# A change to a kernel

A Trainium2 kernel in raw Bass. Each change is traced through the code before it is run; then its result is given, and at the end why.

## The inputs

The reference program's inputs, by name, type and shape:

~~~text
L0_attn_x: float32 [4, 1024, 128]
L0_attn_Wq: float32 [128, 128]
L0_attn_bq: float32 [128]
L0_attn_Wk: float32 [128, 128]
L0_attn_bk: float32 [128]
L0_attn_Wv: float32 [128, 128]
L0_attn_bv: float32 [128]
L0_attn_Wo: float32 [128, 128]
L0_attn_bo: float32 [128]
L0_attn_rel_key: float32 [256, 8]
L0_ffn_w1_w: float32 [512, 128]
L0_ffn_w1_s: float32 [512]
L0_ffn_w2_w: float32 [512, 128]
L0_ffn_w2_s: float32 [512]
L0_ffn_h1_w: float32 [512, 512]
L0_ffn_h1_s: float32 [512]
L0_ffn_h2_w: float32 [512, 512]
L0_ffn_h2_s: float32 [512]
L0_ffn_w3_w: float32 [128, 512]
L0_ffn_w3_s: float32 [128]
~~~

## The kernel

This version passes the check below. Parts that the changes do not touch are left out, as marked.

~~~python
import concourse.bass as bass
from concourse import mybir
from contextlib import ExitStack
F32 = mybir.dt.float32
F32R = mybir.dt.float32r
BF16 = mybir.dt.bfloat16
ALU = mybir.AluOpType
ACT = mybir.ActivationFunctionType
AX = mybir.AxisListType
B, S, E = 4, 1024, 128
HD, H = 8, 16
P = 256
HID = 512
TOK = B * S
BLK = 128
NB = S // BLK
HG = 4
UNITS = B * H // HG
PARTS = 3
ROWS = PARTS * PARTS * HD
# ... lines 21 to 23 left out
MASKED = -1.0e30
GROUPS = [(0,), (1, 7), (2, 6), (3, 5), (4,)]
NG = len(GROUPS)
STEPS = NG * HG
RCH = 16
CHUNKS = 2 * BLK // RCH
HALF = CHUNKS // 2
QB = HG * NB
BG = H // HG
UNIT_QK = PARTS * HD * HG * S
KINDS = 3
BIASCOLS = QB * KINDS * BLK
# ... lines 36 to 46 stand in the diff
        build(nc, ctx, x, Wq, bq, Wk, bk, Wv, bv, Wo, bo, rel, w1, s1, w2, s2, h1, sh1, h2, sh2, w3, s3, out)
def build(nc, ctx, x, Wq, bq, Wk, bk, Wv, bv, Wo, bo, rel, w1, s1, w2, s2, h1, sh1, h2, sh2, w3, s3, out):
    def sb(name, shape, dt=F32, where=ctx):
        return where.enter_context(nc.sbuf_tensor(name, shape, dt))
    def ps(name, shape, where=ctx):
        return where.enter_context(nc.psum_tensor(name, shape, F32))
    def sem(name):
        return ctx.enter_context(nc.semaphore(name))
    q_dram = nc.dram_tensor("q_dram", [UNITS, PARTS, HD, HG, S], BF16, kind="Internal")
    k_dram = nc.dram_tensor("k_dram", [UNITS, HD, PARTS, HG, S], BF16, kind="Internal")
    m_dram = nc.dram_tensor("m_dram", [UNITS, PARTS, HG, S], BF16, kind="Internal")
    v_dram = nc.dram_tensor("v_dram", [B, BG, 128, NB, HG, 32], F32, kind="Internal")
    g_dram = nc.dram_tensor("g_dram", [HD, PARTS, P], BF16, kind="Internal")
# ... lines 60 to 62 left out
    o_all = sb("o_all", [128, UNITS * NB * 32])
# ... lines 64 to 70 left out
    rel_p = sb("rel_p", [HD, PARTS, P], BF16, one)
# ... lines 72 to 81 left out
    q_parts, k_parts = (sb(n, [128, PARTS, S], BF16, one) for n in ("q_parts", "k_parts"))
# ... lines 83 to 86 left out
    m_parts = sb("m_parts", [H, PARTS, S], BF16, one)
# ... lines 88 to 101 left out
    s_tr = sem("s_tr")
    s_xT = sem("s_xT")
    s_q, s_k, s_v = sem("s_q"), sem("s_k"), sem("s_v")
    s_qf, s_kf = sem("s_qf"), sem("s_kf")
    s_part = sem("s_part")
    s_hi = sem("s_hi")
    s_vst = sem("s_vst")
    s_qst, s_kst, s_mst, s_vout = sem("s_qst"), sem("s_kst"), sem("s_mst"), sem("s_vout")
    s_u = sem("s_u")
    LNS = 5
    PRT = 14
    with nc.Block() as block:
        @block.sync
        def _(sp):
# ... lines 116 to 118 left out
                             (r0_c[:, :], ap(rel.tensor, 0, [[0, H], [1, HD], [1, 1]])),
                             (bv_b[:, :, :], ap(bv.tensor, 0, [[0, 128], [0, NB], [1, 128]])),
                             (rel_t[:, :], ap(rel.tensor, 0, [[1, HD], [HD, P]]))):
                sp.dma_start(dst, src).then_inc(s_par, 16)
            sp.dma_start(xin[:, :, :], ap(x.tensor, 0, [[E, 128], [128 * E, NB], [1, E]])).then_inc(s_xin, 16)
            sp.wait_ge(s_gs, 8)
            sp.dma_start(g_dram.ap(), rel_p[:, :, :]).then_inc(s_gst, 16)
            sp.dma_start(gx_dram.ap(), gx[:, :]).then_inc(s_gst, 16)
            sp.wait_ge(s_gst, 32)
            sp.dma_start(g_ext[:, :], ap(gx_dram, 0, [[0, H], [2, HD], [1, 2]])).then_inc(s_gld, 16)
            sp.wait_ge(s_pool, 1)
            sp.dma_start(rel_w[0:ROWS, 0:P], ap(g_dram, 0, [[0, PARTS], [P, HD * PARTS], [1, P]])).then_inc(s_rw, 16)
# ... lines 131 to 137 stand in the diff
                sp.wait_ge(s_vst, b + 1)
                for g in range(BG):
                    sp.dma_start(ap(v_dram, b * (128 * NB * H * 32) + g * (128 * NB * HG * 32),
                                    [[NB * HG * 32, 128], [HG * 32, NB], [1, HG * 32]]),
                                 v_st[:, :, g * HG:(g + 1) * HG, :].rearrange("p n h d -> p n (h d)")).then_inc(s_vout, 16)
                sp.wait_ge(s_part, b * PRT + 9)
                for g in range(BG):
                    rows = slice(g * HG * HD, (g + 1) * HG * HD)
                    for part in range(PARTS):
                        sp.dma_start(ap(q_dram, b * (BG * UNIT_QK) + g * UNIT_QK + part * (HD * HG * S),
                                        [[S, HG], [HG * S, HD], [1, S]]), q_parts[rows, part, :]).then_inc(s_qst, 16)
                        sp.dma_start(ap(k_dram, b * (BG * UNIT_QK) + g * UNIT_QK + part * (HG * S),
                                        [[S, HG], [PARTS * HG * S, HD], [1, S]]), k_parts[rows, part, :]).then_inc(s_kst, 16)
                sp.wait_ge(s_part, b * PRT + PRT)
# ... lines 152 to 157 stand in the diff
            sp.wait_ge(s_kst, 16 * PARTS * BG * B)
            sp.wait_ge(s_mst, 16 * BG * B)
        @block.gpsimd
        def _(pool):
            def step(ins, n):
                ins.then_inc(s_pool, 1)
                pool.wait_ge(s_pool, n)
            step(nc.gpsimd.memset(rel_w[64:KROWS, :], 0.0), 1)
            step(nc.gpsimd.memset(ident[:, :], 0.0), 2)
            step(nc.gpsimd.memset(hmask[:, :], 1.0), 3)
            step(nc.gpsimd.memset(v_st[:, :, :, HD:32], 0.0), 4)
            step(nc.gpsimd.affine_select(out=ident[:, :], in_=ident[:, :], compare_op=ALU.not_equal, fill=1.0,
# ... lines 170 to 176 left out
        def _(dve):
            dve.wait_ge(s_par, 8 * 16)
            nc.vector.tensor_tensor(kb_c[:, :], bk_c[:, :], r0_c[:, :], ALU.add).then_inc(s_gs, 1)
            nc.vector.tensor_scalar(rel_s[:, :], rel_t[:, :], rel_t[:, 0:1], None, ALU.subtract).then_inc(s_gs, 1)
            dve.wait_ge(s_gs, 2)
            nc.vector.tensor_reduce(out=gx[:, 0:1], in_=rel_s[:, :], op=ALU.max, axis=AX.X).then_inc(s_gs, 1)
            nc.vector.tensor_reduce(out=gx[:, 1:2], in_=rel_s[:, :], op=ALU.min, axis=AX.X).then_inc(s_gs, 1)
            nc.vector.tensor_copy(rel_p[:, 0, :], rel_s[:, :]).then_inc(s_gs, 1)
            dve.wait_ge(s_gs, 5)
            nc.vector.tensor_tensor(rel_r[:, :], rel_s[:, :], rel_p[:, 0, :], ALU.subtract).then_inc(s_gs, 1)
            dve.wait_ge(s_gs, 6)
            nc.vector.tensor_copy(rel_p[:, 1, :], rel_r[:, :]).then_inc(s_gs, 1)
            dve.wait_ge(s_gs, 7)
# ... lines 190 to 196 stand in the diff
                    dve.wait_ge(s_part, b * PRT + k)
                dve.wait_ge(s_xin, b * 16 + 16)
                for t in range(NB):
                    last = nc.vector.bn_stats(stats[:, t, :], xin[:, t, :])
                last.then_inc(s_ln, 1)
                wait_alone(dve, s_ln, b * LNS + 1, s_alone)
                for t in range(NB):
                    last = nc.vector.bn_aggr(mv[:, t, :], stats[:, t, :])
                last.then_inc(s_ln, 1)
                ln_wait(2)
                nc.vector.tensor_scalar(var_e[:, :], mv[:, :, 1], EPS, None, ALU.add).then_inc(s_ln, 1)
                dve.wait_ge(s_std, b + 1)
                nc.vector.reciprocal(rstd[:, :], std[:, :]).then_inc(s_ln, 1)
                ln_wait(4)
# ... lines 211 to 217 stand in the diff
                last.then_inc(s_xh, 1)
                dve.wait_ge(s_kf, b + 1)
                nc.vector.tensor_reduce(out=k_ext[:, 0:1], in_=kf[:, :], op=ALU.max, axis=AX.X).then_inc(s_part, 1)
                nc.vector.tensor_reduce(out=k_ext[:, 1:2], in_=kf[:, :], op=ALU.min, axis=AX.X).then_inc(s_part, 1)
                dve.wait_ge(s_qf, b + 1)
                nc.vector.tensor_scalar(q_pos[:, :], qf[:, :], 0.0, None, ALU.max).then_inc(s_part, 1)
                nc.vector.tensor_scalar(q_neg[:, :], qf[:, :], 0.0, None, ALU.min).then_inc(s_part, 1)
                part_wait(2)
                nc.vector.tensor_tensor(k_ext[:, :], k_ext[:, :], g_ext[:, :], ALU.add).then_inc(s_part, 1)
                part_wait(5)
                for e in range(2):
# ... lines 229 to 235 stand in the diff
                nc.vector.tensor_tensor(q_rest[:, :], qf[:, :], q_parts[:, 0, :], ALU.subtract).then_inc(s_part, 1)
                nc.vector.tensor_tensor(k_rest[:, :], kf[:, :], k_parts[:, 0, :], ALU.subtract).then_inc(s_part, 1)
                dve.wait_ge(s_hi, b * 6 + 4)
# ... lines 239 to 245 stand in the diff
                part_wait(11)
                nc.vector.tensor_copy(m_parts[:, 1, :], m_rest[:, :]).then_inc(s_part, 1)
                part_wait(12)
# ... lines 249 to 273 stand in the diff
                nc.scalar.activation(k_parts[:, 0, :], kf[:, :], ACT.Identity).then_inc(s_hi, 1)
                act.wait_ge(s_part, b * PRT + 7)
                nc.scalar.activation(q_parts[:, 1, :], q_rest[:, :], ACT.Identity).then_inc(s_hi, 1)
                act.wait_ge(s_part, b * PRT + 8)
                nc.scalar.activation(k_parts[:, 1, :], k_rest[:, :], ACT.Identity).then_inc(s_hi, 1)
                for j in range(2):
                    act.wait_ge(s_u, b * 2 + j + 1)
# ... lines 281 to 309 stand in the diff
                last.then_inc(s_v, 1)
                pe.wait_ge(s_part, b * PRT + 6)
                for j in range(2):
# ... lines 313 to 318 stand in the diff
    q_sb = [sb(f"q_sb{p}", [KROWS, HG * S], BF16, two) for p in range(2)]
    k_sb = [sb(f"k_sb{p}", [KROWS, HG * S], BF16, two) for p in range(2)]
    v_sb = [sb(f"v_sb{p}", [128, NB, HG * 32], F32, two) for p in range(2)]
    bias = [sb(f"bias{p}", [128, BIASCOLS + 512], F32, two) for p in range(2)]
    probs = [sb(f"probs{p}", [128, HG, 1024], F32, two) for p in range(2)]
    o_raw = sb("o_raw", [128, S], F32, two)
    o_rcp = sb("o_rcp", [128, QB], F32, two)
    ptwo = ExitStack()
    p_s = [ps(f"p_s{p}", [128, 1024], ptwo) for p in range(2)]
    p_o = ps("p_o", [128, S], ptwo)
    p_b = [ps(f"p_b{p}", [128, 512], ptwo) for p in range(2)]
# ... lines 330 to 344 left out
    t_otr = sem("t_otr")
    t_rcp = sem("t_rcp")
    t_o = sem("t_o")
# ... lines 348 to 371 left out
    with nc.Block() as block:
        @block.sync
        def _(sp):
            def load_qk(u, p):
                sp.dma_start(q_sb[p][0:ROWS, :], ap(q_dram, u * UNIT_QK,
                             [[HG * S, PARTS * HD], [0, PARTS], [1, HG * S]])).then_inc(t_q[p], 16)
                sp.dma_start(q_sb[p][ROWS:ROWS + PARTS, :], ap(m_dram, u * (HG * PARTS * S),
                             [[HG * S, PARTS], [1, HG * S]])).then_inc(t_q[p], 16)
                sp.dma_start(k_sb[p][0:ROWS, :], ap(k_dram, u * UNIT_QK,
                             [[0, PARTS], [HG * S, PARTS * HD], [1, HG * S]])).then_inc(t_k[p], 16)
# ... lines 382 to 388 left out
            with sp.Fori(0, UNITS // 2 - 1) as i:
# ... lines 390 to 395 left out
        def _(pool):
# ... lines 397 to 411 left out
            with pool.Fori(0, UNITS // 2 - 1) as i:
# ... lines 413 to 416 left out
            for c in range(HALF):
                masks(((UNITS - 1) * NDVE + dve_count(c), (UNITS - 1) * HALF + c + 1), 1, c)
        @block.tensor
        def _(pe):
            def scores(T, p, s, first=False):
                g, h = divmod(s, HG)
                if not first:
# ... lines 424 to 433 left out
            def relative(before, p, c, first=False):
                if not first:
# ... lines 436 to 456 left out
                j, c, i, end = pieces[piece]
                for h in range(HG):
                    last = nc.tensor.matmul(p_o[32 * h:32 * h + 32, i:end], v_sb[p][:, j, h * 32:(h + 1) * 32],
                                            probs[(p + g) % 2][:, h, c:c + end - i],
                                            start=(j == 0), stop=(j == (3 if end <= 512 else 4)))
                if piece == len(pieces) - 1:
                    last.then_inc(t_pv, 1)
            def unit(u, p, last_unit):
                T0 = u * STEPS
                for s in range(HG, STEPS):
                    g, h = divmod(s, HG)
# ... lines 468 to 474 stand in the diff
                        c = s - HG
                        if c == 0:
                            pe.wait_ge(t_q[1 - p], 2 * loads_next(u, p))
                        relative(copies((u + 1) * NDVE, (u + 1) * len(ACT_CH), c), 1 - p, c)
                if last_unit:
                    values(T0 + STEPS, p, NG - 1, 0)
                else:
                    pe.wait_ge(t_k[1 - p], loads_next(u, p))
                    for s in range(HG):
                        scores(T0 + STEPS + s, 1 - p, s)
                        if s == 1:
                            values(T0 + STEPS, p, NG - 1, 0)
                pe.wait_ge(t_oraw, u + 1)
                for n in range(NB):
                    last = nc.tensor.transpose(p_o[:, n * BLK:(n + 1) * BLK], o_raw[:, n * BLK:(n + 1) * BLK], ident[:, :])
                last.then_inc(t_otr, 1)
            turn = [None]
            def loads(u, p):
                return turn[0] * 16 + 16
            def loads_next(u, p):
                return turn[0] * 16 + 16 + 16 * p
            pe.wait_ge(t_q[0], 32)
            for c in range(CHUNKS):
                relative(copies(0, 0, c) if c >= 2 else None, 0, c, first=c < 2)
# ... lines 499 to 505 stand in the diff
            turn[0] = UNITS // 2 - 1
            unit(UNITS - 2, 0, False)
            unit(UNITS - 1, 1, True)
        @block.vector
        def _(dve):
            def add(T, p, s):
                g, h = divmod(s, HG)
                dve.wait_ge(t_s, T + 1)
                for j, col, n in tile_cols(g):
                    nb = min(KINDS, n)
                    start = h * (NB * KINDS * BLK) + j * (KINDS * BLK)
# ... lines 517 to 528 left out
            def unit(u, p, last_unit):
                for s in range(HG, STEPS):
                    add(u * STEPS + s, p, s)
                    c = s - HG
                    if not last_unit and c not in ACT_CH:
                        copy_bank((u + 1) * CHUNKS + c + 1, 1 - p, c)
                if not last_unit:
                    ready(u + 1)
                    for s in range(HG):
                        add((u + 1) * STEPS + s, 1 - p, s)
                dve.wait_ge(t_otr, u + 1)
                o_t = p_o[:, :].rearrange("p (q d) -> p q d", d=32)
                nc.vector.reciprocal(o_rcp[:, :], o_t[:, :, HD]).then_inc(t_rcp, 1)
                dve.wait_ge(t_rcp, u + 1)
                dst = o_all[:, bass.ds(u * (QB * HD), QB * HD)]
                nc.vector.tensor_tensor(dst.rearrange("p (q d) -> p q d", d=HD), o_t[:, :, 0:HD],
                                        o_rcp[:, :].unsqueeze(2).broadcast_to([128, QB, HD]), ALU.mult).then_inc(t_o, 1)
            for c in range(CHUNKS):
                if c not in ACT_CH:
                    copy_bank(c + 1, 0, c)
# ... lines 549 to 555 stand in the diff
            unit(UNITS - 1, 1, True)
        @block.scalar
        def _(act):
            def exps(u, p, s):
                g, h = divmod(s, HG)
                act.wait_ge(t_add, u * STEPS + s + 1)
                width = sum(n for _, _, n in tile_cols(g)) * BLK
                nc.scalar.activation(probs[(p + g) % 2][:, h, 0:width], p_s[s % 2][:, 0:width], ACT.Exp,
                                     scale=SCALE).then_inc(t_exp, 1)
            def copy_bank(n, buf, c):
                act.wait_ge(t_bmm, n)
                nc.scalar.activation(bias_q(buf, 1, c), p_b[c % 2][:, :].rearrange("p (r q) -> p q r", q=QB),
                                     ACT.Copy).then_inc(t_beva, 1)
# ... lines 569 to 575 stand in the diff
                    if not last_unit and c in ACT_CH:
                        copy_bank((u + 1) * CHUNKS + c + 1, 1 - p, c)
                if not last_unit:
                    act.wait_ge(t_pv, u * NG + NG - 1)
# ... lines 580 to 586 stand in the diff
                    exps(u + 1, 1 - p, 3)
            for c in sorted(ACT_CH):
# ... lines 589 to 595 stand in the diff
            unit(UNITS - 1, 1, True)
    ptwo.close()
    two.close()
    stage3(nc, ctx, sb, ps, sem, ident, o_all, x, Wo, bo, w1, s1, w2, s2, h1, sh1, h2, sh2, w3, s3, out)
def stage3(nc, ctx, sb, ps, sem, ident, o_all, x, Wo, bo, w1, s1, w2, s2, h1, sh1, h2, sh2, w3, s3, out):
    wo_sb = sb("wo_sb", [128, 128])
    bo_b = sb("bo_b", [128, NB, 128])
    s1_c, s2_c, sh1_c, sh2_c = (sb(n, [128, HC]) for n in ("s1_c", "s2_c", "sh1_c", "sh2_c"))
    s3_c = sb("s3_c", [128, 1])
    WEIGHTS = [("w1", w1, HC, E), ("w2", w2, HC, E), ("h1", h1, HC, HID), ("h2", h2, HC, HID), ("w3", w3, 1, HID)]
    wnat = [sb(f"{n}_nat", [128, rows, cols]) for n, _, rows, cols in WEIGHTS]
# ... lines 607 to 630 left out
    a_tr = sem("a_tr")
    a_oT = sem("a_oT")
    a_y = sem("a_y")
    a_ln = sem("a_ln")
    a_sd = sem("a_sd")
    a_keep = sem("a_keep")
    a_xtr = sem("a_xtr")
    a_hi, a_lo = sem("a_hi"), sem("a_lo")
    LNS = 14
    wbanks = []
    for w, (_, _, rows, cols) in enumerate(WEIGHTS):
        for k in range(cols // 128):
            wbanks.append((w, k, rows))
    with nc.Block() as block:
        @block.sync
        def _(sp):
            loads = [(wo_sb[:, :], Wo), (bo_b[:, :, :], ap(bo.tensor, 0, [[0, 128], [0, NB], [1, 128]])),
                     (s3_c[:, :], s3.rearrange("(p a) -> p a", a=1))]
            loads += [(d[:, :], ap(v.tensor, 0, [[1, 128], [128, HC]]))
                      for d, v in ((s1_c, s1), (s2_c, s2), (sh1_c, sh1), (sh2_c, sh2))]
# ... lines 651 to 659 stand in the diff
            for n, (w, k, rows) in enumerate(wbanks):
                if n >= 4:
                    pe.wait_ge(a_whi, n - 3)
                    pe.wait_ge(a_wlo, n - 3)
                for r in range(rows):
# ... lines 665 to 673 stand in the diff
                pe.wait_ge(a_oT, b + 1)
                for t in range(NB):
                    last = nc.tensor.matmul(p_y[:, t * 128:(t + 1) * 128], oT[:, t * 128:(t + 1) * 128], wo_sb[:, :],
                                            start=True, stop=True)
                last.then_inc(a_y, 1)
                pe.wait_ge(a_ln, b * LNS + 14)
# ... lines 680 to 697 stand in the diff
                act.wait_ge(a_ln, b * LNS + 8)
                nc.scalar.activation(x1_all[:, bass.ds(b * S, S)], x1c[:, :, :].rearrange("p n e -> p (n e)"),
                                     ACT.Copy).then_inc(a_keep, 1)
                act.wait_ge(a_ln, b * LNS + 11)
# ... lines 702 to 707 stand in the diff
                dve.wait_ge(a_whi, n + 1)
# ... lines 709 to 715 stand in the diff
                def norm(src, k, sd):
                    for t in range(NB):
                        last = nc.vector.bn_stats(st3[:, t, :], src[:, t, :])
                    last.then_inc(a_ln, 1)
                    wait_alone(dve, a_ln, b * LNS + k + 1, a_alone)
                    for t in range(NB):
                        last = nc.vector.bn_aggr(mv3[:, t, :], st3[:, t, :])
                    step(last, k + 2)
                    nc.vector.tensor_scalar(ve3[:, :], mv3[:, :, 1], EPS, None, ALU.add).then_inc(a_ln, 1)
                    dve.wait_ge(a_sd, b * 2 + sd)
                    step(nc.vector.reciprocal(rs3[:, :], sd3[:, :]), k + 4)
# ... lines 727 to 733 stand in the diff
                for t in range(NB):
                    last = nc.vector.tensor_scalar(y[:, t, :], y[:, t, :], rs3[:, t:t + 1], nm3[:, t:t + 1],
# ... lines 736 to 742 stand in the diff
                    last = nc.vector.tensor_scalar(y[:, t, :], x1c[:, t, :], rs3[:, t:t + 1], nm3[:, t:t + 1],
                                                   ALU.mult, ALU.add)
                last.then_inc(a_ln, 1)
# ... lines 746 to 751 stand in the diff
    prod = sb("prod", [128, HC, FC])
    hid_hi = [sb(f"hid{k}_hi", [128, HC, FC], F32R) for k in range(2)]
    hid_lo = [sb(f"hid{k}_lo", [128, HC, FC], F32R) for k in range(2)]
    zT = sb("zT", [128, FC])
    NT = FC // 128
    st4 = sb("st4", [128, NT, 6])
    mv4 = sb("mv4", [128, NT, 2])
    ve4, sd4, rs4, nm4 = (sb(n, [128, NT]) for n in ("ve4", "sd4", "rs4", "nm4"))
    yn = sb("yn", [128, NT, 128])
    res = sb("res", [128, NT, 128])
    p_z = [ps(f"p_z{k}", [128, FC]) for k in range(6)]
    p_t = ps("p_t", [128, FC])
    f_alone = sem("f_alone")
    f_z = sem("f_z")
    f_act = sem("f_act")
    f_mul = sem("f_mul")
    f_hi = sem("f_hi")
    f_lo = sem("f_lo")
    f_zT = sem("f_zT")
    f_tr = sem("f_tr")
    f_ln = sem("f_ln")
    f_sd = sem("f_sd")
    f_out = sem("f_out")
    ZT = 4 * HC + 1
    FLN = 6
# ... lines 777 to 790 stand in the diff
                    n = len(hi)
                    for k in range(n):
                        nc.tensor.matmul(bank[:, :], whi[w][:, k, cols], hi[k], start=(k == 0), stop=False)
                        nc.tensor.matmul(bank[:, :], whi[w][:, k, cols], lo[k], start=False, stop=False)
                        last = nc.tensor.matmul(bank[:, :], wlo[w][:, k, cols], hi[k], start=False, stop=(k == n - 1))
                    last.then_inc(f_z, 1)
                xin_hi, xin_lo = [x1T_hi[:, bass.ds(c * FC, FC)]], [x1T_lo[:, bass.ds(c * FC, FC)]]
                for o in range(HC):
# ... lines 799 to 828 stand in the diff
                    for o in range(HC):
                        tile = (2 + l) * HC + o
                        act.wait_ge(f_z, c * ZT + tile + 1)
                        nc.scalar.activation(act_f[:, o, :], p_z[tile % 6][:, :], ACT.Gelu,
                                             scale=sc[:, o:o + 1]).then_inc(f_act, 1)
                act.wait_ge(f_z, c * ZT + ZT)
# ... lines 835 to 855 stand in the diff
                    dve.wait_ge(f_mul, c * HC + o + 1)
# ... lines 857 to 863 stand in the diff
                    last = nc.vector.bn_stats(st4[:, t, :], p_t[:, t * 128:(t + 1) * 128])
                last.then_inc(f_ln, 1)
                wait_alone(dve, f_ln, c * FLN + 1, f_alone)
                for t in range(NT):
                    last = nc.vector.bn_aggr(mv4[:, t, :], st4[:, t, :])
                step(last, 2)
                nc.vector.tensor_scalar(ve4[:, :], mv4[:, :, 1], EPS, None, ALU.add).then_inc(f_ln, 1)
                dve.wait_ge(f_sd, c + 1)
                step(nc.vector.reciprocal(rs4[:, :], sd4[:, :]), 4)
                for t in range(NT):
# ... lines 874 to 883 stand in the diff
def kernel(**inputs):
    import numpy as _np
    import concourse.bacc as _bacc
    from concourse import mybir as _mybir
    from concourse.bass_utils import run_bass_kernel_spmd as _run
    nc = _bacc.Bacc("TRN2", target_bir_lowering=False, num_devices=1)
    arrays, args = {}, []
    for name in _INS:
        a = _np.ascontiguousarray(inputs[name])
        arrays[f"in_{name}_dram"] = a
        args.append(nc.dram_tensor(f"in_{name}_dram", a.shape, _mybir.dt.from_np(a.dtype), kind="ExternalInput").ap())
    args.append(nc.dram_tensor("out_dram", (B, S, E), _mybir.dt.float32, kind="ExternalOutput").ap())
# ... lines 896 to 898 left out
~~~

## The check

Each version is built for the chip and then run in the instruction-level simulator with its race detector on. The run must end, and the outputs must be finite and agree with the reference within bounds. A version can fail by a data race, a semaphore race, a deadlock, NaN or inf, wrong values, a read of memory that it has not written, or a refusal by the build. The simulator fills memory that was never written with NaN and refuses most reads of bytes that still belong to an earlier tile.

## Change 1, to the kernel above

~~~diff
--- before.py
+++ after.py
@@ -36,11 +36,17 @@
 FC = 512
 NFC = TOK // FC
 HC = HID // 128
+def is_first(u):
+    return isinstance(u, int) and u == 0
 def ap(handle, offset, dims):
     return bass.AP(handle, offset, dims)
 def wait_alone(eng, sem, value, passed):
     eng.wait_ge(sem, value)
     eng.sem_inc(passed, 1)
+def turns(eng, n, body):
+    body(0, True)
+    with eng.Fori(1, n) as i:
+        body(i, False)
 def attention_ffn(nc, x, Wq, bq, Wk, bk, Wv, bv, Wo, bo, rel, w1, s1, w2, s2, h1, sh1, h2, sh2, w3, s3, out):
     with ExitStack() as ctx:
         ctx.enter_context(nc.allow_non_contiguous_dma(reason="small parameters"))
@@ -131,7 +137,7 @@
             sp.dma_start(rel_w[0:ROWS, P:P + BLK],
                          ap(g_dram, 0, [[0, PARTS], [P, HD * PARTS], [1, BLK]])).then_inc(s_rw, 16)
             sp.wait_ge(s_rw, 32)
-            with sp.Fori(0, B) as b:
+            def batch(b, first):
                 sp.wait_ge(s_xh, b + 1)
                 nxt = (b + 1) % B
                 sp.dma_start(xin[:, :, :], ap(x.tensor, nxt * (S * E), [[E, 128], [128 * E, NB], [1, E]])).then_inc(s_xin, 16)
@@ -152,6 +158,7 @@
                 for g in range(BG):
                     sp.dma_start(ap(m_dram, b * (H * PARTS * S) + g * (HG * PARTS * S), [[S, HG], [HG * S, PARTS], [1, S]]),
                                  m_parts[g * HG:(g + 1) * HG, :, :]).then_inc(s_mst, 16)
+            turns(sp, B, batch)
             sp.wait_ge(s_xin, 16 * (B + 1))
             sp.wait_ge(s_vout, 16 * (BG) * B)
             sp.wait_ge(s_qst, 16 * PARTS * BG * B)
@@ -190,7 +197,7 @@
             nc.vector.tensor_tensor(rel_p[:, 2, :], rel_r[:, :], rel_p[:, 1, :], ALU.subtract).then_inc(s_gs, 1)
             dve.wait_ge(s_gld, 16)
             dve.wait_ge(s_pool, 8)
-            with dve.Fori(0, B) as b:
+            def batch(b, first):
                 def ln_wait(k):
                     dve.wait_ge(s_ln, b * LNS + k)
                 def part_wait(k):
@@ -211,7 +218,8 @@
                 nc.vector.scalar_tensor_tensor(out=nmr[:, :], in0=mv[:, :, 0], scalar=-1.0, in1=rstd[:, :],
                                                op0=ALU.mult, op1=ALU.mult).then_inc(s_ln, 1)
                 ln_wait(5)
-                dve.wait_ge(s_tr, b * 2)
+                if not first:
+                    dve.wait_ge(s_tr, b * 2)
                 for t in range(NB):
                     last = nc.vector.tensor_scalar(xh[:, t, :], xin[:, t, :], rstd[:, t:t + 1], nmr[:, t:t + 1],
                                                    ALU.mult, ALU.add)
@@ -229,7 +237,8 @@
                     last = nc.vector.tensor_scalar(k_sel[:, e, :], hmask[:, :], k_ext[:, e:e + 1], None, ALU.mult)
                 last.then_inc(s_part, 1)
                 dve.wait_ge(s_v, b + 1)
-                dve.wait_ge(s_vout, b * (16 * BG))
+                if not first:
+                    dve.wait_ge(s_vout, b * (16 * BG))
                 nc.vector.tensor_tensor(v_st[:, :, :, 0:HD], p_v[:, :].rearrange("p (n h d) -> p n h d", n=NB, h=H),
                                         bv_b[:, :, :].rearrange("p n (h d) -> p n h d", h=H), ALU.add).then_inc(s_vst, 1)
                 dve.wait_ge(s_hi, b * 6 + 2)
@@ -239,7 +248,8 @@
                 nc.vector.tensor_tensor(q_parts[:, 2, :], q_rest[:, :], q_parts[:, 1, :], ALU.subtract)
                 nc.vector.tensor_tensor(k_parts[:, 2, :], k_rest[:, :], k_parts[:, 1, :], ALU.subtract).then_inc(s_part, 1)
                 dve.wait_ge(s_hi, b * 6 + 6)
-                dve.wait_ge(s_mst, b * (16 * BG))
+                if not first:
+                    dve.wait_ge(s_mst, b * (16 * BG))
                 nc.vector.tensor_copy(m_parts[:, 0, :], m_neg[:, :]).then_inc(s_part, 1)
                 part_wait(10)
                 nc.vector.tensor_tensor(m_rest[:, :], m_neg[:, :], m_parts[:, 0, :], ALU.subtract).then_inc(s_part, 1)
@@ -249,25 +259,30 @@
                 nc.vector.tensor_tensor(m_rest[:, :], m_rest[:, :], m_parts[:, 1, :], ALU.subtract).then_inc(s_part, 1)
                 part_wait(13)
                 nc.vector.tensor_copy(m_parts[:, 2, :], m_rest[:, :]).then_inc(s_part, 1)
+            turns(dve, B, batch)
         @block.scalar
         def _(act):
             act.wait_ge(s_gs, 1)
             act.wait_ge(s_par, 8 * 16)
-            with act.Fori(0, B) as b:
+            def batch(b, first):
                 act.wait_ge(s_ln, b * LNS + 3)
                 nc.scalar.activation(std[:, :], var_e[:, :], ACT.Sqrt).then_inc(s_std, 1)
-                act.wait_ge(s_v, b)
+                if not first:
+                    act.wait_ge(s_v, b)
                 for j in range(2):
                     act.wait_ge(s_tr, b * 2 + j + 1)
                     nc.scalar.activation(xT[:, j * 512:(j + 1) * 512], p_tr[:, j * 512:(j + 1) * 512],
                                          ACT.Identity).then_inc(s_xT, 1)
                 act.wait_ge(s_q, b + 1)
-                act.wait_ge(s_part, b * PRT)
+                if not first:
+                    act.wait_ge(s_part, b * PRT)
                 nc.scalar.activation(qf[:, :], p_q[:, :], ACT.Identity, bias=bq_c[:, 0:1]).then_inc(s_qf, 1)
                 act.wait_ge(s_k, b + 1)
                 nc.scalar.activation(kf[:, :], p_k[:, :], ACT.Identity, bias=kb_c[:, 0:1]).then_inc(s_kf, 1)
-                act.wait_ge(s_qst, b * (16 * PARTS * BG))
-                act.wait_ge(s_kst, b * (16 * PARTS * BG))
+                if not first:
+                    act.wait_ge(s_qst, b * (16 * PARTS * BG))
+                if not first:
+                    act.wait_ge(s_kst, b * (16 * PARTS * BG))
                 act.wait_ge(s_qf, b + 1)
                 nc.scalar.activation(q_parts[:, 0, :], qf[:, :], ACT.Identity).then_inc(s_hi, 1)
                 act.wait_ge(s_kf, b + 1)
@@ -281,29 +296,34 @@
                     last = nc.scalar.activation(m_neg[:, j * 512:(j + 1) * 512], p_tr[0:H, j * 512:(j + 1) * 512],
                                                 ACT.Identity, scale=-1.0)
                     last.then_inc(s_hi, 1)
+            turns(act, B, batch)
         @block.tensor
         def _(pe):
             pe.wait_ge(s_par, 8 * 16)
             pe.wait_ge(s_pool, 8)
-            with pe.Fori(0, B) as b:
+            def batch(b, first):
                 pe.wait_ge(s_xh, b + 1)
-                pe.wait_ge(s_hi, b * 6)
+                if not first:
+                    pe.wait_ge(s_hi, b * 6)
                 for t in range(NB):
                     last = nc.tensor.transpose(p_tr[:, t * 128:(t + 1) * 128], xh[:, t, :], ident[:, :])
                     if t % 4 == 3:
                         last.then_inc(s_tr, 1)
                 pe.wait_ge(s_xT, b * 2 + 2)
-                pe.wait_ge(s_qf, b)
+                if not first:
+                    pe.wait_ge(s_qf, b)
                 for j in range(2):
                     last = nc.tensor.matmul(p_q[:, j * 512:(j + 1) * 512], wq_sb[:, :], xT[:, j * 512:(j + 1) * 512],
                                             start=True, stop=True)
                 last.then_inc(s_q, 1)
-                pe.wait_ge(s_kf, b)
+                if not first:
+                    pe.wait_ge(s_kf, b)
                 for j in range(2):
                     last = nc.tensor.matmul(p_k[:, j * 512:(j + 1) * 512], wk_sb[:, :], xT[:, j * 512:(j + 1) * 512],
                                             start=True, stop=True)
                 last.then_inc(s_k, 1)
-                pe.wait_ge(s_vst, b)
+                if not first:
+                    pe.wait_ge(s_vst, b)
                 for t in range(NB):
                     last = nc.tensor.matmul(p_v[:, t * 128:(t + 1) * 128], xT[:, t * 128:(t + 1) * 128], wv_sb[:, :],
                                             start=True, stop=True)
@@ -313,6 +333,7 @@
                     c = slice(j * 512, (j + 1) * 512)
                     nc.tensor.matmul(p_tr[0:H, c], k_sel[:, 0, :], q_pos[:, c], start=True, stop=False)
                     nc.tensor.matmul(p_tr[0:H, c], k_sel[:, 1, :], q_neg[:, c], start=False, stop=True).then_inc(s_u, 1)
+            turns(pe, B, batch)
     pone.close()
     one.close()
     two = ExitStack()
@@ -468,7 +489,8 @@
                     scores(T0 + s, p, s)
                     if g == 1 and h == 1:
                         pe.wait_ge(t_v[p], loads(u, p))
-                        pe.wait_ge(t_o, u)
+                        if not is_first(u):
+                            pe.wait_ge(t_o, u)
                     if h >= 1:
                         values(T0 + g * HG, p, g - 1, h - 1)
                     if not last_unit:
@@ -499,7 +521,10 @@
             pe.wait_ge(t_k[0], 16)
             for s in range(HG):
                 scores(s, 0, s, first=s < 2)
-            with pe.Fori(0, UNITS // 2 - 1) as i:
+            turn[0] = 0
+            unit(0, 0, False)
+            unit(1, 1, False)
+            with pe.Fori(1, UNITS // 2 - 1) as i:
                 turn[0] = i
                 for p in range(2):
                     unit(i * 2 + p, p, False)
@@ -549,7 +574,9 @@
             ready(0)
             for s in range(HG):
                 add(s, 0, s)
-            with dve.Fori(0, UNITS // 2 - 1) as i:
+            unit(0, 0, False)
+            unit(1, 1, False)
+            with dve.Fori(1, UNITS // 2 - 1) as i:
                 for p in range(2):
                     unit(i * 2 + p, p, False)
             unit(UNITS - 2, 0, False)
@@ -569,7 +596,7 @@
             def unit(u, p, last_unit):
                 for s in range(HG, STEPS):
                     g, h = divmod(s, HG)
-                    if h == 0:
+                    if h == 0 and not (is_first(u) and g == 1):
                         act.wait_ge(t_pv, u * NG + g - 1)
                     exps(u, p, s)
                     c = s - HG
@@ -580,7 +607,8 @@
                     exps(u + 1, 1 - p, 0)
                     exps(u + 1, 1 - p, 1)
                 act.wait_ge(t_pv, u * NG + NG)
-                act.wait_ge(t_otr, u)
+                if not is_first(u):
+                    act.wait_ge(t_otr, u)
                 nc.scalar.activation(o_raw[:, :], p_o[:, :], ACT.Copy).then_inc(t_oraw, 1)
                 if not last_unit:
                     exps(u + 1, 1 - p, 2)
@@ -589,7 +617,9 @@
                 copy_bank(c + 1, 0, c)
             for s in range(HG):
                 exps(0, 0, s)
-            with act.Fori(0, UNITS // 2 - 1) as i:
+            unit(0, 0, False)
+            unit(1, 1, False)
+            with act.Fori(1, UNITS // 2 - 1) as i:
                 for p in range(2):
                     unit(i * 2 + p, p, False)
             unit(UNITS - 2, 0, False)
@@ -651,9 +681,11 @@
             loads += [(d[:, :, :], v.rearrange("(r p) c -> p r c", p=128)) for d, (_, v, _, _) in zip(wnat, WEIGHTS)]
             for dst, src in loads:
                 sp.dma_start(dst, src).then_inc(a_ld, 16)
-            with sp.Fori(0, B) as b:
-                sp.wait_ge(a_ln, b * LNS)
+            def batch(b, first):
+                if not first:
+                    sp.wait_ge(a_ln, b * LNS)
                 sp.dma_start(xres[:, :, :], ap(x.tensor, b * (S * E), [[E, 128], [128 * E, NB], [1, E]])).then_inc(a_x, 16)
+            turns(sp, B, batch)
         @block.tensor
         def _(pe):
             pe.wait_ge(a_ld, 12 * 16)
@@ -665,9 +697,10 @@
                     last = nc.tensor.transpose(p_w[n % 4][:, r * 128:(r + 1) * 128],
                                                wnat[w][:, r, k * 128:(k + 1) * 128], ident[:, :])
                 last.then_inc(a_w, 1)
-            with pe.Fori(0, B) as b:
+            def batch(b, first):
                 pe.wait_ge(a_oc, b + 1)
-                pe.wait_ge(a_lo, b)
+                if not first:
+                    pe.wait_ge(a_lo, b)
                 for t in range(NB):
                     last = nc.tensor.transpose(p_a[:, t * 128:(t + 1) * 128], o_cur[:, t, :], ident[:, :])
                 last.then_inc(a_tr, 1)
@@ -680,18 +713,21 @@
                 for t in range(NB):
                     last = nc.tensor.transpose(p_a[:, t * 128:(t + 1) * 128], y[:, t, :], ident[:, :])
                 last.then_inc(a_xtr, 1)
+            turns(pe, B, batch)
         @block.scalar
         def _(act):
             for n, (w, k, rows) in enumerate(wbanks):
                 act.wait_ge(a_w, n + 1)
                 nc.scalar.activation(whi[w][:, k, :], p_w[n % 4][:, 0:rows * 128], ACT.Copy).then_inc(a_whi, 1)
-            with act.Fori(0, B) as b:
-                act.wait_ge(a_tr, b)
+            def batch(b, first):
+                if not first:
+                    act.wait_ge(a_tr, b)
                 src = o_all[:, bass.ds(b * (NB * 128), NB * 128)].rearrange("p (g n d) -> p n g d", g=BG, n=NB)
                 nc.scalar.activation(o_cur[:, :, :].rearrange("p n (g d) -> p n g d", g=BG), src,
                                      ACT.Copy).then_inc(a_oc, 1)
                 act.wait_ge(a_tr, b + 1)
-                act.wait_ge(a_y, b)
+                if not first:
+                    act.wait_ge(a_y, b)
                 nc.scalar.activation(oT[:, :], p_a[:, :], ACT.Copy).then_inc(a_oT, 1)
                 act.wait_ge(a_ln, b * LNS + 4)
                 nc.scalar.activation(sd3[:, :], ve3[:, :], ACT.Sqrt).then_inc(a_sd, 1)
@@ -702,6 +738,7 @@
                 nc.scalar.activation(sd3[:, :], ve3[:, :], ACT.Sqrt).then_inc(a_sd, 1)
                 act.wait_ge(a_xtr, b + 1)
                 nc.scalar.activation(x1T_hi[:, bass.ds(b * S, S)], p_a[:, :], ACT.Copy).then_inc(a_hi, 1)
+            turns(act, B, batch)
         @block.vector
         def _(dve):
             for n, (w, k, rows) in enumerate(wbanks):
@@ -709,7 +746,7 @@
                 nc.vector.tensor_tensor(wlo[w][:, k, :], p_w[n % 4][:, 0:rows * 128],
                                         whi[w][:, k, :].bitcast(F32), ALU.subtract).then_inc(a_wlo, 1)
             dve.wait_ge(a_ld, 12 * 16)
-            with dve.Fori(0, B) as b:
+            def batch(b, first):
                 def step(ins, k):
                     ins.then_inc(a_ln, 1)
                     dve.wait_ge(a_ln, b * LNS + k)
@@ -727,7 +764,8 @@
                     step(nc.vector.scalar_tensor_tensor(out=nm3[:, :], in0=mv3[:, :, 0], scalar=-1.0, in1=rs3[:, :],
                                                         op0=ALU.mult, op1=ALU.mult), k + 5)
                 dve.wait_ge(a_y, b + 1)
-                dve.wait_ge(a_xtr, b)
+                if not first:
+                    dve.wait_ge(a_xtr, b)
                 step(nc.vector.tensor_tensor(y[:, :, :], p_y[:, :].rearrange("p (n e) -> p n e", n=NB), bo_b[:, :, :],
                                              ALU.add), 1)
                 norm(y, 1, 1)
@@ -736,7 +774,8 @@
                                                    ALU.mult, ALU.add)
                 step(last, 7)
                 dve.wait_ge(a_x, b * 16 + 16)
-                dve.wait_ge(a_keep, b)
+                if not first:
+                    dve.wait_ge(a_keep, b)
                 step(nc.vector.tensor_tensor(x1c[:, :, :], y[:, :, :], xres[:, :, :], ALU.add), 8)
                 norm(x1c, 8, 2)
                 for t in range(NB):
@@ -746,6 +785,7 @@
                 dve.wait_ge(a_hi, b + 1)
                 nc.vector.tensor_tensor(x1T_lo[:, bass.ds(b * S, S)], p_a[:, :],
                                         x1T_hi[:, bass.ds(b * S, S)].bitcast(F32), ALU.subtract).then_inc(a_lo, 1)
+            turns(dve, B, batch)
     pb.close()
     big.close()
     act_f = sb("act_f", [128, HC, FC])
@@ -777,14 +817,15 @@
     with nc.Block() as block:
         @block.sync
         def _(sp):
-            with sp.Fori(0, NFC) as c:
+            def chunk(c, first):
                 sp.wait_ge(f_ln, c * FLN + FLN)
                 sp.dma_start(ap(out.tensor, c * (FC * E), [[E, 128], [128 * E, NT], [1, E]]),
                              res[:, :, :]).then_inc(f_out, 16)
+            turns(sp, NFC, chunk)
             sp.wait_ge(f_out, 16 * NFC)
         @block.tensor
         def _(pe):
-            with pe.Fori(0, NFC) as c:
+            def chunk(c, first):
                 def layer(tile, w, o, hi, lo):
                     bank = p_z[tile % 6]
                     cols = slice(o * 128, (o + 1) * 128)
@@ -799,30 +840,37 @@
                     for w in range(2):
                         tile = 2 * o + w
                         if tile == 4:
-                            pe.wait_ge(f_zT, c)
+                            if not first:
+                                pe.wait_ge(f_zT, c)
                         if tile == 6:
-                            pe.wait_ge(f_act, c * (3 * HC) + 1)
+                            if not first:
+                                pe.wait_ge(f_act, c * (3 * HC) + 1)
                         if tile == 7:
                             pe.wait_ge(f_mul, c * HC + 1)
                         layer(tile, w, o, xin_hi, xin_lo)
                 for l in range(2):
-                    pe.wait_ge(f_lo, c * (3 * HC) + (l + 1) * HC)
+                    if not first:
+                        pe.wait_ge(f_lo, c * (3 * HC) + (l + 1) * HC)
                     hi, lo = ([t[l % 2][:, k, :] for k in range(HC)] for t in (hid_hi, hid_lo))
                     for o in range(HC):
                         layer((2 + l) * HC + o, 2 + l, o, hi, lo)
-                pe.wait_ge(f_lo, c * (3 * HC) + 3 * HC)
+                if not first:
+                    pe.wait_ge(f_lo, c * (3 * HC) + 3 * HC)
                 layer(4 * HC, 4, 0, *([t[0][:, k, :] for k in range(HC)] for t in (hid_hi, hid_lo)))
                 pe.wait_ge(f_zT, c + 1)
-                pe.wait_ge(f_ln, c * FLN)
+                if not first:
+                    pe.wait_ge(f_ln, c * FLN)
                 for t in range(NT):
                     last = nc.tensor.transpose(p_t[:, t * 128:(t + 1) * 128], zT[:, t * 128:(t + 1) * 128], ident[:, :])
                 last.then_inc(f_tr, 1)
+            turns(pe, NFC, chunk)
         @block.scalar
         def _(act):
-            with act.Fori(0, NFC) as c:
+            def chunk(c, first):
                 for o in range(HC):
                     act.wait_ge(f_z, c * ZT + 2 * o + 1)
-                    act.wait_ge(f_lo, c * (3 * HC))
+                    if not first:
+                        act.wait_ge(f_lo, c * (3 * HC))
                     nc.scalar.activation(act_f[:, o, :], p_z[(2 * o) % 6][:, :], ACT.Silu,
                                          scale=s1_c[:, o:o + 1]).then_inc(f_act, 1)
                 for l, sc in ((0, sh1_c), (1, sh2_c)):
@@ -835,21 +883,25 @@
                 nc.scalar.activation(zT[:, :], p_z[(4 * HC) % 6][:, :], ACT.Copy, scale=s3_c[:, 0:1]).then_inc(f_zT, 1)
                 act.wait_ge(f_ln, c * FLN + 3)
                 nc.scalar.activation(sd4[:, :], ve4[:, :], ACT.Sqrt).then_inc(f_sd, 1)
+            turns(act, NFC, chunk)
         @block.vector
         def _(dve):
-            with dve.Fori(0, NFC) as c:
+            def chunk(c, first):
                 def split(src, l, o, k):
                     nc.vector.tensor_copy(hid_hi[l][:, o, :], src).then_inc(f_hi, 1)
-                    dve.wait_ge(f_hi, c * (3 * HC) + k + 1)
+                    if not first:
+                        dve.wait_ge(f_hi, c * (3 * HC) + k + 1)
                     nc.vector.tensor_tensor(hid_lo[l][:, o, :], src, hid_hi[l][:, o, :].bitcast(F32),
                                             ALU.subtract).then_inc(f_lo, 1)
                 def step(ins, k):
                     ins.then_inc(f_ln, 1)
                     dve.wait_ge(f_ln, c * FLN + k)
-                dve.wait_ge(f_z, c * ZT)
+                if not first:
+                    dve.wait_ge(f_z, c * ZT)
                 for o in range(HC):
                     dve.wait_ge(f_z, c * ZT + 2 * o + 2)
-                    dve.wait_ge(f_act, c * (3 * HC) + o + 1)
+                    if not first:
+                        dve.wait_ge(f_act, c * (3 * HC) + o + 1)
                     nc.vector.scalar_tensor_tensor(out=prod[:, o, :], in0=p_z[(2 * o + 1) % 6][:, :],
                                                    scalar=s2_c[:, o:o + 1], in1=act_f[:, o, :],
                                                    op0=ALU.mult, op1=ALU.mult).then_inc(f_mul, 1)
@@ -857,7 +909,8 @@
                     split(prod[:, o, :], 0, o, o)
                 for l in range(2):
                     for o in range(HC):
-                        dve.wait_ge(f_act, c * (3 * HC) + (l + 1) * HC + o + 1)
+                        if not first:
+                            dve.wait_ge(f_act, c * (3 * HC) + (l + 1) * HC + o + 1)
                         split(act_f[:, o, :], 1 - l, o, (l + 1) * HC + o)
                 dve.wait_ge(f_tr, c + 1)
                 for t in range(NT):
@@ -874,10 +927,12 @@
                     last = nc.vector.tensor_scalar(yn[:, t, :], p_t[:, t * 128:(t + 1) * 128], mv4[:, t, 0:1],
                                                    rs4[:, t:t + 1], ALU.subtract, ALU.mult)
                 step(last, 5)
-                dve.wait_ge(f_out, c * 16)
+                if not first:
+                    dve.wait_ge(f_out, c * 16)
                 nc.vector.tensor_tensor(res[:, :, :], yn[:, :, :],
                                         x1_all[:, bass.ds(c * FC, FC)].rearrange("p (n e) -> p n e", n=NT),
                                         ALU.add).then_inc(f_ln, 1)
+            turns(dve, NFC, chunk)
 _INS = ['L0_attn_x', 'L0_attn_Wq', 'L0_attn_bq', 'L0_attn_Wk', 'L0_attn_bk', 'L0_attn_Wv', 'L0_attn_bv', 'L0_attn_Wo',
         'L0_attn_bo', 'L0_attn_rel_key', 'L0_ffn_w1_w', 'L0_ffn_w1_s', 'L0_ffn_w2_w', 'L0_ffn_w2_s', 'L0_ffn_h1_w',
         'L0_ffn_h1_s', 'L0_ffn_h2_w', 'L0_ffn_h2_s', 'L0_ffn_w3_w', 'L0_ffn_w3_s']
~~~

### Trace

1. Hunks in order.
 - Helpers: `is_first(u)` and `turns(eng, n, body)`, which calls `body(0, True)` and then `Fori(1, n)` with `first=False`.
 - Stage 1 (SP, DVE, ACT, PE): `Fori(0, B)` becomes `turns(..., B, batch)`. Guarded waits: `s_tr`, `s_vout`, `s_mst`, `s_v`, `s_part`, `s_qst`, `s_kst`, `s_hi`, `s_qf`, `s_kf`, `s_vst`.
 - Stage 2: PE, DVE and ACT peel units 0 and 1 and loop from 1. Guarded: `t_o`, `t_otr`, and `t_pv` at g == 1.
 - Stage 3: `turns(..., B, batch)` on four engines. Guarded: `a_ln` on SP, `a_lo`, `a_tr`, `a_y`, `a_xtr`, `a_keep`.
 - Stage 4: `turns(..., NFC, chunk)` on four engines. Guarded on PE: `f_zT`, `f_act`, `f_lo` twice, `f_ln`. On ACT: `f_lo`. On DVE: `f_hi`, `f_z`, `f_act` twice, `f_out`. Buffers: `p_z[0..5]`, `act_f`, `prod`, `hid_hi`, `hid_lo`, `p_t`, `zT`, `res`.

2. Trip counts of `turns`. B = 4 gives trip 0 in Python and trips 1, 2, 3 in `Fori(1, 4)`. NFC = 4096 / 512 = 8 gives trip 0 and trips 1 to 7. Does an integer index break an address? `nxt = (b + 1) % B` is 1 at b = 0, and `bass.ds(b * S, S)` starts at 0. All four engines of each block count the same total, so totals such as `s_xin` >= 16 * (B + 1) are unaffected. This closes.

3. Stage 1 guards: a dropped wait is harmless on trip 0 if its threshold there is 0. The thresholds are `b * 2`, `b * (16 * BG)` (twice), `b`, `b * PRT`, `b * (16 * PARTS * BG)` (twice), `b * 6`, and `b` three times on PE. At b = 0 each is 0. At b = 1 they are back, for example `s_hi` >= 6 and `s_part` >= 14. The waits with a constant part stay unguarded: `act.wait_ge(s_q, b + 1)`, `pe.wait_ge(s_xT, b * 2 + 2)`, `dve.wait_ge(s_v, b + 1)`. Nothing is lost here.

4. Stage 2. UNITS = 4 * 16 / 4 = 16. The old loop ran i = 0..6, units 0..13; the new one runs units 0 and 1 by hand, then i = 1..6, units 2..13, then 14 and 15. The PE sets `turn[0] = 0` before the peeled pair, so `loads` returns 16 and `loads_next` returns 16 for p = 0 and 32 for p = 1, as at i = 0 before. `t_o` >= u and `t_otr` >= u are 0 at u = 0. `t_pv` >= `u * NG + g - 1` is 0 at u = 0, g = 1; at g = 2 the threshold is 1 and the guard keeps it. Could `is_first` also fire inside the loop, where u is an expression of `i`? `isinstance(u, int)` is then false, or u is at least 2, so the wait stays either way. The unprinted bodies of `scores`, `relative` and `masks` are not altered. Closed.

5. Stage 3. SP drops `a_ln` >= `b * LNS`; PE drops `a_lo` >= b; ACT drops `a_tr` >= b and `a_y` >= b; DVE drops `a_xtr` >= b and `a_keep` >= b. All are 0 at b = 0. Kept: `a_oc` >= b + 1, `a_x` >= b * 16 + 16, `a_ln` >= b * LNS + 14. Closed.

6. Stage 4, guards with threshold 0 at c = 0: `f_zT` >= c, `f_ln` >= c * FLN, ACT's `f_lo` >= c * 12, DVE's `f_z` >= c * 17, `f_out` >= c * 16. These lose nothing.

7. Stage 4, DVE's first product. The lines are `if not first:` and `dve.wait_ge(f_act, c * (3 * HC) + o + 1)`. At c = 0, o = 0 the threshold is 1, not 0. The reader is `scalar_tensor_tensor(... in1=act_f[:, o, :])`; the writer is ACT's `activation(act_f[:, o, :], p_z[(2 * o) % 6][:, :], ACT.Silu ...)`. Does another wait order them? DVE still waits `f_z` >= 2, raised by PE's tile 1. ACT waits `f_z` >= 1. PE reaches tile 1 without any wait on ACT: tiles 0 and 1 have no wait of their own in `chunk`. Thus `f_z` = 2 says nothing about ACT's write of `act_f[:, 0, :]`. The write and the read are on two engines, and the overview of the Trainium skill states that engines run in parallel and are ordered only by semaphores. Followed to the failure: an unordered write and read of `act_f[:, 0, :]`. The same holds for o = 1, 2, 3.

8. PE tile 6, at o = 3, w = 0. `bank = p_z[tile % 6]` is `p_z[0]`, read by ACT's Silu for o = 0. The wait `f_act` >= `c * 12 + 1` has threshold 1 at c = 0 and is dropped. Could a later-looking wait cover it? `f_mul` >= 1 stands at tile 7, after tile 6 has been issued, and in any case the product at o = 0 no longer waits for ACT. So tile 6 may write `p_z[0]` while ACT reads it. The PSUM page of the Trainium skill says such a pair on one bank and quadrant raises a collision and is not arbitrated by the hardware. Second fault.

9. PE layers at l = 0 and 1. The threshold of `f_lo` is (l + 1) * 4 = 4 and 8 at c = 0, and 12 for tile 16. All three are dropped. Tile 8 reads `hid_hi[0][:, 0..3, :]` and `hid_lo[0]`. The only ordering left is `f_mul` >= 1, which precedes the split of o = 0. The slices for o = 1..3 need three further products on DVE, so PE can read them before any write. Tiles 8 and 9 also reuse `p_z[2]` and `p_z[3]`, still read for o = 1 by ACT and DVE. Race, and possibly a read of unwritten bytes.

10. `split`. `tensor_copy(hid_hi...)` is followed by a `tensor_tensor` that reads `hid_hi`; `f_hi` >= k + 1 is dropped at c = 0. Is the DVE's own order enough? The VectorE page of the Trainium skill warns that the drain between two DVE instructions does not make a same-engine read-after-write safe, so no order holds here either.

11. DVE's gelu splits: `f_act` >= (l + 1) * 4 + o + 1, that is 5 to 12 at c = 0, is dropped. `split(act_f[:, o, :], ...)` can read `act_f` while ACT is writing the Gelu result, or while it still holds the Silu result. Wrong values could follow as well.

12. Could the dropped waits produce a hang? Every increment is unchanged and only waits are removed, so no cycle is added. Trips 1 to 7 keep all the waits. No new operand or shape appears, so nothing gives the build a reason to refuse.

13. Weighing. Stages 1 to 3 are clean, since each guarded threshold is 0 on the peeled trip. Stage 4 fails in chunk 0. Earliest in program order is step 7: `act_f[:, 0, :]` written by ACT and read by DVE with no semaphore between them, on every schedule unordered. Then come the copy and subtract on DVE, `p_z[0]` at tile 6, and `hid_hi` at tile 8. Unwritten reads and NaN depend on timing, whereas the missing order does not. The forecast is a data race, with a read of unwritten memory as the nearest alternative.

Verdict before the run: it fails with a data race (chance of passing: 2 in 100).

### Result

The version failed with a data race.

~~~text
PsumBankConflict: PSUM bank conflict (core 0): Activation READ(p_z0) and the earlier PE WRITE(p_z0) both use PSUM bank 0, partitions 0-31, and nothing orders them: the earlier instruction is PE instruction #6017 and engine Activation is only synchronized with PE instructions through #5999.
Prior Instruction I-5511 :  PE Matmult out=[dt.float32@p_z0_set:[[512, 128], [1, 512]]] in=[dt.float32r@x1T_hi_set:[[4096, 128], [1, 512]], dt.float32r@w1_lo_set+384:[[512, 128], [1, 128]]] start_tensor_calc=False stop_tensor_calc=True tile_size=(128, 128) tile_position=(0, 0)  update:S[f_z]++1
Current Instruction I-5809 : ACT Activation wait:S[f_z]>=1 out=[dt.float32@act_f_set:[[2048, 128], [1, 512]]] in=[dt.float32@p_z0_set:[[512, 128], [1, 512]], 0, dt.float32@s1_c_set:[[4, 128], [1, 1]], 0] func=ActivationFunctionType.Silu  update:S[f_act]++1
~~~

## Trying a fix

Step 8 found it: the prior matmul reads `w1_lo` at offset 384, hence o = 3, tile 6, writing `p_z0`; the current Silu waits only `f_z` >= 1. The dropped `f_act` >= 1 must return, as must the other nonzero thresholds of steps 7 and 9 to 11.

~~~diff
--- before.py
+++ after.py
@@ -844,17 +844,14 @@
                                 pe.wait_ge(f_zT, c)
                         if tile == 6:
-                            if not first:
-                                pe.wait_ge(f_act, c * (3 * HC) + 1)
+                            pe.wait_ge(f_act, c * (3 * HC) + 1)
                         if tile == 7:
                             pe.wait_ge(f_mul, c * HC + 1)
                         layer(tile, w, o, xin_hi, xin_lo)
                 for l in range(2):
-                    if not first:
-                        pe.wait_ge(f_lo, c * (3 * HC) + (l + 1) * HC)
+                    pe.wait_ge(f_lo, c * (3 * HC) + (l + 1) * HC)
                     hi, lo = ([t[l % 2][:, k, :] for k in range(HC)] for t in (hid_hi, hid_lo))
                     for o in range(HC):
                         layer((2 + l) * HC + o, 2 + l, o, hi, lo)
-                if not first:
-                    pe.wait_ge(f_lo, c * (3 * HC) + 3 * HC)
+                pe.wait_ge(f_lo, c * (3 * HC) + 3 * HC)
                 layer(4 * HC, 4, 0, *([t[0][:, k, :] for k in range(HC)] for t in (hid_hi, hid_lo)))
                 pe.wait_ge(f_zT, c + 1)
@@ -890,6 +887,5 @@
                 def split(src, l, o, k):
                     nc.vector.tensor_copy(hid_hi[l][:, o, :], src).then_inc(f_hi, 1)
-                    if not first:
-                        dve.wait_ge(f_hi, c * (3 * HC) + k + 1)
+                    dve.wait_ge(f_hi, c * (3 * HC) + k + 1)
                     nc.vector.tensor_tensor(hid_lo[l][:, o, :], src, hid_hi[l][:, o, :].bitcast(F32),
                                             ALU.subtract).then_inc(f_lo, 1)
@@ -901,6 +897,5 @@
                 for o in range(HC):
                     dve.wait_ge(f_z, c * ZT + 2 * o + 2)
-                    if not first:
-                        dve.wait_ge(f_act, c * (3 * HC) + o + 1)
+                    dve.wait_ge(f_act, c * (3 * HC) + o + 1)
                     nc.vector.scalar_tensor_tensor(out=prod[:, o, :], in0=p_z[(2 * o + 1) % 6][:, :],
                                                    scalar=s2_c[:, o:o + 1], in1=act_f[:, o, :],
@@ -910,6 +905,5 @@
                 for l in range(2):
                     for o in range(HC):
-                        if not first:
-                            dve.wait_ge(f_act, c * (3 * HC) + (l + 1) * HC + o + 1)
+                        dve.wait_ge(f_act, c * (3 * HC) + (l + 1) * HC + o + 1)
                         split(act_f[:, o, :], 1 - l, o, (l + 1) * HC + o)
                 dve.wait_ge(f_tr, c + 1)
~~~

Chunk 0 regains all six waits whose thresholds are nonzero, so tile 6 follows the first Silu, and the products, splits and later layers follow their writers. Every guard left in place drops a threshold of 0. The counts are those of the passing kernel, so no wait becomes unreachable. The remaining risk is a second fault elsewhere in the peeled trips, which looks small because the peeling keeps every increment. Chance of passing: 95 in 100.

The patched version passed the check.

The pass confirms the six restored waits together; the run on a chip was not made, and no hunk was tested alone. The patch cures the fault: each wait orders chunk 0's own accesses. It gives up the six guards with nonzero thresholds, while the peeled trips and the guards at threshold 0 stay.

## Why change 1 failed

The deciding rule comes from the code: a first-trip wait may be dropped only if its threshold is 0 there, or if what remains already orders the accesses it guards. Before the change the same wait stood in every trip, chunk 0 included, and kept tile 6 behind the first Silu's read. On a chip an overlap of the two engines in that bank and quadrant raises an error and corrupts data, and a late Silu would read tile 6's values. Whether they overlap in time is not run.

The trace in hindsight. The forecast before the change ran was right. Step 8 decided it: it found the exact pair that the run reported. Step 13 is false in its ranking: "Earliest in program order is step 7" compares accesses of different engines, which program order does not do, and the run reported step 8's pair. The thresholds recounted in steps 7 to 11 hold. The further faults of steps 7, 9, 10 and 11 were not run separately; the patched version restores the waits for all of them. Step 4 closed the stage 2 peeling as safe, and the patched version, which keeps it, bears that out in the simulator.

To carry over. When a first loop trip is peeled and its waits are dropped, evaluate each threshold at index 0: a wait whose threshold is 0 there can go. One that a constant such as `+ 1` or `(l + 1) * HC` keeps above 0 counts increments made in that trip or before the loop, so it can go only where what remains already orders the accesses it guards.
